# A change to a kernel

A Trainium2 kernel in raw Bass. Each change is traced through the code before it is run; then its result is given, and at the end why.

## The inputs

From the reference program:

~~~python
kernel_name = 'mk_conv_seq_d2_conv_nchw256_r2_9fb0ec'
_drawn_inputs = setup_inputs
def setup_inputs(seed: int=0):
    np.random.seed(seed)
    _w = jnp.asarray
    def _rec_inputs():
        import jax
        import jax.numpy as jnp
        _gk = jax.random.key(seed)
        x = 7.22e-05 + 1 * jax.random.normal(jax.random.fold_in(_gk, 1), (8, 128, 32, 32), jnp.float32)
        return x
    x = _rec_inputs()
    def _L0_conv_setup():
        import jax, jax.numpy as jnp
        import numpy as np
        C = 128
        C_BAR = C // 8
        key = jax.random.key(seed)
        ks = jax.random.split(key, 8)
        B, H, W = (8, 32, 32)
        s = lambda fan_in: 1.0 / np.sqrt(fan_in)
        x = jax.random.normal(ks[0], (B, C, H, W), dtype=jnp.float32)
        Wf = jax.random.normal(ks[1], (C_BAR, C), dtype=jnp.float32) * s(C)
        bf = jax.random.normal(ks[2], (C_BAR,), dtype=jnp.float32) * 0.01
        Wg = jax.random.normal(ks[3], (C_BAR, C), dtype=jnp.float32) * s(C)
        bg = jax.random.normal(ks[4], (C_BAR,), dtype=jnp.float32) * 0.01
        Wh = jax.random.normal(ks[5], (C, C), dtype=jnp.float32) * s(C)
        bh = jax.random.normal(ks[6], (C,), dtype=jnp.float32) * 0.01
        gamma = jnp.full((1,), 0.5, dtype=jnp.float32)
        return {'x': x, 'Wf': Wf, 'bf': bf, 'Wg': Wg, 'bg': bg, 'Wh': Wh, 'bh': bh, 'gamma': gamma}
    _L0_conv_all = _L0_conv_setup()
    _L0_conv_in = {k: v for k, v in _L0_conv_all.items() if k in ('Wf', 'bf', 'Wg', 'bg', 'Wh', 'bh', 'gamma')}
    del _L0_conv_all
    def _L1_conv_setup():
        import jax, jax.numpy as jnp
        import numpy as np
        NUM_GROUPS = 32
        NUM_FEATURES = 128
        EPS = 1e-05
        key = jax.random.key(seed)
        x = jax.random.normal(key, (32, NUM_FEATURES, 32, 32), dtype=jnp.float32)
        gamma = jnp.ones((NUM_FEATURES,), jnp.float32)
        beta = jnp.zeros((NUM_FEATURES,), jnp.float32)
        return {'x': x, 'gamma': gamma, 'beta': beta}
    _L1_conv_all = _L1_conv_setup()
    _L1_conv_in = {k: v for k, v in _L1_conv_all.items() if k in ('gamma', 'beta')}
    del _L1_conv_all
    return {'x': x, 'L0_conv_Wf': _L0_conv_in['Wf'], 'L0_conv_bf': _L0_conv_in['bf'], 'L0_conv_Wg': _L0_conv_in['Wg'], 'L0_conv_bg': _L0_conv_in['bg'], 'L0_conv_Wh': _L0_conv_in['Wh'], 'L0_conv_bh': _L0_conv_in['bh'], 'L0_conv_gamma': _L0_conv_in['gamma'], 'L1_conv_gamma': _L1_conv_in['gamma'], 'L1_conv_beta': _L1_conv_in['beta']}
def setup_inputs(seed=0):
    import zlib
    import numpy as np
    out = dict(_drawn_inputs(seed))
    spreads = {'L1_conv_gamma': (1.0, 0.2), 'L1_conv_beta': (0.0, 0.1)}
    factors = {'L0_conv_bf': 5.102, 'L0_conv_bg': 8.0, 'L0_conv_bh': 3.777}
    for name, (base, spread) in spreads.items():
        noise = np.random.default_rng([zlib.crc32(name.encode()), seed]).standard_normal(out[name].shape)
        drawn = base * np.exp(spread * noise) if base else spread * noise
        out[name] = jnp.asarray(drawn.astype(out[name].dtype))
    for name, factor in factors.items():
        out[name] = (out[name] * factor).astype(out[name].dtype)
    return out
~~~

## The kernel

This version passes the check below. Parts that the changes do not touch are left out, as marked.

~~~python
from contextlib import ExitStack
import numpy as np
import concourse.bass as bass
from concourse import mybir
F32 = mybir.dt.float32
F32R = mybir.dt.float32r
BF16 = mybir.dt.bfloat16
U32 = mybir.dt.uint32
ALU = mybir.AluOpType
ACT = mybir.ActivationFunctionType
# ... lines 11 to 32 stand in the diff
        def ps(name, shape):
# ... lines 34 to 54 stand in the diff
        squares = sb("squares", [P, N])
        yT = sb("yT", [P, T, 2 * P], F32R)
        gram_high = sb("gram_high", [P, P])
        gram_rows = sb("gram_rows", [P, P])
        sums = sb("sums", [P, H, B])
# ... lines 60 to 78 left out
        scl = sb("scl", [P, B])
        msc = sb("msc", [P, B])
        minv = sb("minv", [P, B])
        shf = sb("shf", [P, B])
        s_ps = [ps(f"s_ps{i}", [P, N]) for i in range(2)]
        o_ps = ps("o_ps", [P, N])
        w_ps = ps("w_ps", [P, N])
        head_in = [sem("head_in0"), sem("head_in1")]
        x_in = [None] + [sem(f"x_in{b}") for b in range(1, B)]
        table_in = sem("table_in")
        wfg_in = sem("wfg_in")
        const_in = sem("const_in")
# ... lines 91 to 102 stand in the diff
        max_ready = sem("max_ready")
        exp_done = sem("exp_done")
        rinv_ready = sem("rinv_ready")
        high_ready = sem("high_ready")
        low_ready = sem("low_ready")
        vh_ready = sem("vh_ready")
# ... lines 109 to 115 stand in the diff
        nsq_ready = sem("nsq_ready")
        rnorm_ready = sem("rnorm_ready")
        yT_made = sem("yT_made")
        yT_high = sem("yT_high")
        yT_ready = sem("yT_ready")
        gram_made = sem("gram_made")
        gram_half = sem("gram_half")
        gram_scaled = sem("gram_scaled")
        gram_turned = sem("gram_turned")
        gram_added = sem("gram_added")
# ... lines 126 to 136 left out
        v_out = sem("v_out")
        a_head = sem("a_head")
        a_out = sem("a_out")
# ... lines 140 to 199 stand in the diff
                                            ALU.max).then_inc(nsq_ready, 1)
                else:
                    pool.wait_ge(sq_ready, L + 2)
                    nc.gpsimd.tensor_scalar(nsq[:, L:B], last_sq[:, 0:1], last_sq[:, 1:2], NORM_FLOOR ** 2,
                                            ALU.add, ALU.max).then_inc(nsq_ready, 1)
# ... lines 205 to 210 stand in the diff
                nc.gpsimd.tensor_tensor(inv[:, g], var[:, g], mhalf[:, g], ALU.pow).then_inc(inv_ready, 1)
        @block.scalar
        def _(act):
            act.dma_start(wd[:, 0:WHT], wide[:, 0:WHT]).then_inc(wfg_in, 16)
# ... lines 215 to 282 stand in the diff
            for h in range(H):
                act.wait_ge(yT_made, L + 1 + h)
                nc.scalar.activation(yT[:, h * TH:(h + 1) * TH, 0:P],
                                     s_ps[h][:, halves[0]].rearrange("p (t c) -> p t c", c=P),
# ... lines 287 to 336 stand in the diff
            def scale_gram(b, product):
                dve.wait_ge(gram_made, b + 1)
                dve.wait_ge(rnorm_ready, b + 1)
                nc.vector.tensor_scalar(gram_high[:, :], product[:, 0:P], rnorm[:, b:b + 1], 0.5,
                                        ALU.mult, ALU.mult).then_inc(gram_half, 1)
                dve.wait_ge(gram_half, b + 1)
                nc.vector.scalar_tensor_tensor(gram_rows[:, :], product[:, P:2 * P], rnorm[:, b:b + 1],
                                               gram_high[:, :], ALU.mult, ALU.add).then_inc(gram_scaled, 1)
            def add_gram(b, turned):
                dve.wait_ge(gram_turned, b + 1)
# ... lines 347 to 411 stand in the diff
                                    ALU.add).then_inc(sums_ready, 1)
            dve.wait_ge(y_ready, H * B)
            nc.vector.tensor_tensor(stats[:, 0:B], sums[:, 0, :], sums[:, 1, :], ALU.add).then_inc(sums_ready, 1)
            add_gram(L, o_ps[:, BANK:BANK + P])
# ... lines 416 to 420 left out
            dve.wait_ge(gram_added, B + 1)
            step(nc.vector.tensor_scalar(half_mean[:, :], half_cos[:, :], 1.0 / B, None, ALU.mult))
            dve.wait_ge(half_turned, 1)
            step(nc.vector.scalar_tensor_tensor(cos[:, :], s_ps[0][:, BANK:BANK + P], 1.0 / B, half_mean[:, :],
                                                ALU.mult, ALU.add))
            step(nc.vector.scalar_tensor_tensor(nabs[:, :], cos[:, :], -1.0, cos[:, :], ALU.mult, ALU.min))
            step(nc.vector.max(top[:, :], nabs[:, :]))
            step(nc.vector.max_index(top_at[:, :], top[:, :], nabs[:, :]))
            iota = wd[:, IOTA:IOTA + P].rearrange("p (a c) -> p a c", a=1).to_broadcast([P, PARTNERS, P])
# ... lines 430 to 432 left out
            nc.vector.tensor_scalar(shares[:, :], stats[:, :], 1.0 / ((PARTNERS + 1) * N), None,
                                    ALU.mult).then_inc(sums_ready, 1)
            dve.wait_ge(member_T, 1)
            nc.vector.tensor_copy(memberT[:, :], w_ps[:, 0:P]).then_inc(memberT_ready, 1)
            dve.wait_ge(mom_made, 1)
            step(nc.vector.tensor_copy(mean[:, :], o_ps[:, 0:B]))
            step(nc.vector.tensor_tensor(msq[:, :], mean[:, :], mean[:, :], ALU.mult))
            nc.vector.scalar_tensor_tensor(var[:, :], o_ps[:, B:2 * B], GN_EPS, msq[:, :], ALU.add,
                                           ALU.subtract).then_inc(var_ready, 1)
            step(nc.vector.tensor_scalar(msc[:, :], mean[:, :], wd[:, GNG:GNG + 1], -1.0, ALU.mult, ALU.mult))
            for n, g in enumerate(GROUPS):
                dve.wait_ge(inv_ready, n + 1)
                nc.vector.tensor_scalar(scl[:, g], inv[:, g], wd[:, GNG:GNG + 1], None,
                                        ALU.mult).then_inc(scale_ready, 1)
                if n == 0:
                    nc.vector.tensor_scalar(shf[:, g], msc[:, g], inv[:, g], wd[:, GNB:GNB + 1], ALU.mult,
                                            ALU.add).then_inc(shift_ready, 1)
                else:
                    step(nc.vector.tensor_tensor(minv[:, g], inv[:, g], msc[:, g], ALU.mult))
                    nc.vector.tensor_scalar(shf[:, g], minv[:, g], wd[:, GNB:GNB + 1], None,
                                            ALU.add).then_inc(shift_ready, 1)
# ... lines 454 to 464 stand in the diff
            def keep_warm(to):
# ... lines 466 to 503 stand in the diff
                                               source[:, t * P:(t + 1) * P], ident)
                return last
            def gram(to, tiles):
                for t in tiles:
                    last = nc.tensor.matmul(to[:, 0:2 * P], yT[:, t, 0:P], yT[:, t, :], start=(t == 0),
                                            stop=(t == T - 1))
                return last
# ... lines 511 to 590 stand in the diff
            last.then_inc(gram_made, 1)
            turn_gram(L, o_ps[:, BANK:BANK + P])
            pe.wait_ge(gram_added, B + 1)
            nc.tensor.transpose(s_ps[0][:, BANK:BANK + P], half_cos[:, :], ident).then_inc(half_turned, 1)
            pe.wait_ge(ident_ready, 1)
            nc.tensor.matmul(w_ps[:, 0:P], ident_b[:, :], ident_b[:, :], start=True, stop=False)
            pe.wait_ge(partners_ready, 1)
            for k in range(PARTNERS):
                last = nc.tensor.matmul(w_ps[:, 0:P], partner[:, k, :], ident_b[:, :], start=False,
                                        stop=(k == PARTNERS - 1))
            last.then_inc(member_T, 1)
            pe.wait_ge(memberT_ready, 1)
            pe.wait_ge(sums_ready, 3)
            nc.tensor.matmul(o_ps[:, 0:2 * B], memberT[:, :], shares[:, :], start=True, stop=True).then_inc(mom_made, 1)
def kernel(x, L0_conv_Wf, L0_conv_bf, L0_conv_Wg, L0_conv_bg, L0_conv_Wh, L0_conv_bh, L0_conv_gamma,
# ... lines 606 to 609 left out
    a = {k: np.asarray(v) for k, v in locals().items() if k.startswith(("x", "L"))}
    B, C, Hh, Ww = a["x"].shape
    CB = a["L0_conv_Wf"].shape[0]
    wide = np.zeros((P, WIDE), f32)
    wide[:, WFG:WFG + P] = np.concatenate([a["L0_conv_Wf"].T] * 4 + [a["L0_conv_Wg"].T] * 4, axis=1)
# ... lines 615 to 618 left out
    wide[:, BFG] = np.concatenate([a["L0_conv_bf"]] * 4 + [a["L0_conv_bg"]] * 4)
    low = np.repeat(np.array([0, 1, 0, 1, 0, 0, 1, 1], f32), CB)
    wide[:, NMASK] = np.where(low > 0, f32(-1), f32(0))
    wide[:, GAMMA] = a["L0_conv_gamma"][0]
    wide[:, GNG] = a["L1_conv_gamma"]
    wide[:, GNB] = a["L1_conv_beta"]
    arrays = {"x_dram": np.ascontiguousarray(a["x"].reshape(B, C, Hh * Ww)), "wide_dram": wide}
    nc = bacc.Bacc("TRN2", target_bir_lowering=False, num_devices=1)
    args = [nc.dram_tensor(k, v.shape, F32, kind="ExternalInput").ap() for k, v in arrays.items()]
    args.append(nc.dram_tensor("out_dram", (B, C, Hh * Ww), F32, kind="ExternalOutput").ap())
    build(nc, *args)
    r = run_bass_kernel_spmd(nc, [arrays], core_ids=[0])
    return r.results[0]["out_dram"].reshape(B, C, Hh, Ww)
~~~

## The check

Each version is built for the chip and then run in the instruction-level simulator with its race detector on. The run must end, and the outputs must be finite and agree with the reference within bounds. A version can fail by a data race, a semaphore race, a deadlock, NaN or inf, wrong values, a read of memory that it has not written, or a refusal by the build. The simulator fills memory that was never written with NaN and refuses most reads of bytes that still belong to an earlier tile. The race detector takes semaphore waits and drains, with what follows from them, as order. Queue order serves between TensorE's matmuls and transposes, except in the row-tile case below; on another engine it does not order a compute instruction's write after an earlier compute instruction's read, whatever the distance. It also counts as data races, when nothing orders them, two engines on one PSUM bank and 32-partition quadrant, reads included; two matmuls from different row tiles of one tiling mode into one bank and quadrant; and two Pool instructions in which different Q7 cores both read or both write the same 16 partitions, the cores being counted from each operand's start partition. A wait on an engine's compute instruction covers its earlier compute instructions. Most reads of SBUF or PSUM bytes last written under another tensor's name are refused, padding included.

## Change 1, to the kernel above

~~~diff
--- before.py
+++ after.py
@@ -11,22 +11,39 @@
 AX_X = mybir.AxisListType.X
 P = 128
 BANK = 512
-AHEAD = 3
+AHEAD = 4
 SCALED = 2
-SPLIT = (3, 7)
+PROBS = 6
+PARTS = 5
 PARTNERS = 3
 NORM_FLOOR = 1e-12
 GN_EPS = 1e-5
 WARM_UPS = 8
 WFG, BFG, NMASK, GAMMA, GNG, GNB, WHT = 0, 128, 129, 130, 131, 132, 133
 BH, IDENT, IOTA, WIDE = WHT + 128, WHT + 256, WHT + 384, WHT + 512
+WHOLE_FIRST = (0, 1, 2, 4)
+WHOLE_LATER = (0, 4)
+SCORED_FIRST = (3, 4, 6, 7, 9, 10, 11, 12)
 def build(nc, x, wide, out):
     B, C, N = x.shape
     T = N // P
     H = N // BANK
     KP = 4 * 16
-    assert C == P and H == 2 and T == 8 and B % 2 == 0 and B >= 4
-    assert all(SCALED <= t < T for t in SPLIT)
+    TH = T // H
+    L = B - 1
+    TILES = T * B
+    assert C == P and H == 2 and T == 8 and B >= 3
+    def is_split(n):
+        return n % T not in (WHOLE_FIRST if n < T else WHOLE_LATER)
+    SPLIT_TILES = [n for n in range(TILES) if is_split(n)]
+    WHOLE_TILES = [n for n in range(TILES) if not is_split(n)]
+    split_at = {n: i for i, n in enumerate(SPLIT_TILES)}
+    whole_at = {n: i for i, n in enumerate(WHOLE_TILES)}
+    def scored_before(b, t):
+        return min(SCORED_FIRST[t] if b == 0 else T * b + t + AHEAD + 1, TILES)
+    def newly_scored(b, t):
+        before = SCORED_FIRST[0] if b == 0 and t == 0 else scored_before(*divmod(T * b + t - 1, T))
+        return range(before, scored_before(b, t))
     with ExitStack() as ctx:
         def sb(name, shape, dt=F32):
             return ctx.enter_context(nc.sbuf_tensor(name, shape, dt))
@@ -34,21 +51,20 @@
             return ctx.enter_context(nc.psum_tensor(name, shape, F32))
         def sem(name):
             return ctx.enter_context(nc.semaphore(name))
-        x_all = sb("x_all", [P, B, N])
-        y_all = sb("y_all", [P, B, N])
+        xy = sb("xy", [P, B, N])
         wd = sb("wd", [P, WIDE])
         warm = sb("warm", [P, BANK], BF16)
-        fg32 = sb("fg32", [P, N])
+        low_bias = sb("low_bias", [P, 1])
         fg_neg = sb("fg_neg", [P, N], F32R)
-        f_parts = [sb(f"f_parts{i}", [P, N], F32R) for i in range(2)]
-        g_parts = [sb(f"g_parts{i}", [P, N], F32R) for i in range(2)]
+        fg_parts = [sb(f"fg_parts{i}", [P, N], F32R) for i in range(2)]
+        g_rows = [sb(f"g_rows{i}", [P, N], F32R) for i in range(2)]
         values = [sb(f"values{i}", [P, T, P]) for i in range(2)]
-        probs = [sb(f"probs{i}", [P, N]) for i in range(T)]
+        probs = [sb(f"probs{i}", [P, N]) for i in range(PROBS)]
         vnorm = [sb(f"vnorm{i}", [P, P]) for i in range(T)]
-        probs_high = [sb(f"probs_high{i}", [P, N], F32R) for i in range(len(SPLIT))]
-        probs_low = [sb(f"probs_low{i}", [P, N], F32R) for i in range(len(SPLIT))]
-        v_high = [sb(f"v_high{i}", [P, P], F32R) for i in range(len(SPLIT))]
-        v_low = [sb(f"v_low{i}", [P, P], F32R) for i in range(len(SPLIT))]
+        probs_high = [sb(f"probs_high{i}", [P, N], F32R) for i in range(PARTS)]
+        probs_low = [sb(f"probs_low{i}", [P, N], F32R) for i in range(PARTS)]
+        v_high = [sb(f"v_high{i}", [P, P], F32R) for i in range(T)]
+        v_low = [sb(f"v_low{i}", [P, P], F32R) for i in range(T)]
         nmax = sb("nmax", [P, T])
         rsum = sb("rsum", [P, T])
         rinv = sb("rinv", [P, T])
@@ -91,12 +107,12 @@
         warm_set = sem("warm_set")
         halves_set = sem("halves_set")
         zeros_set = sem("zeros_set")
+        bias_ready = sem("bias_ready")
         fg_proj = sem("fg_proj")
-        fg_copied = sem("fg_copied")
         neg_ready = sem("neg_ready")
-        g_ready = sem("g_ready")
-        f_head = sem("f_head")
-        f_ready = sem("f_ready")
+        parts_ready = sem("parts_ready")
+        g_head = sem("g_head")
+        g_moved = [sem("g_moved0"), sem("g_moved1")]
         v_proj = sem("v_proj")
         v_ready = sem("v_ready")
         scores = sem("scores")
@@ -109,7 +125,7 @@
         vl_ready = sem("vl_ready")
         vn_ready = sem("vn_ready")
         first_half = sem("first_half")
-        probs_used = sem("probs_used")
+        attended = sem("attended")
         y_ready = sem("y_ready")
         sq_ready = sem("sq_ready")
         sums_ready = sem("sums_ready")
@@ -140,60 +156,47 @@
         stored = sem("stored")
         ident = wd[:, IDENT:IDENT + P]
         halves = [slice(h * BANK, (h + 1) * BANK) for h in range(H)]
-        TH = T // H
-        L = B - 1
+        f_rows, g_part_rows = slice(0, KP), slice(KP, P)
         ACT_IMAGES = [b for b in range(B) if b % 3 == 2]
         VEC_IMAGES = [b for b in range(1, B) if b % 3 != 2]
         GROUPS = [slice(0, 1), slice(1, 3), slice(3, B)]
         def shifts_for(b):
             return next(n for n, g in enumerate(GROUPS) if b < g.stop) + 1
-        WHOLE = [t for t in range(T) if t not in SPLIT]
-        def ahead(b, t, par):
-            return (b, t, par) if t < T else (b + 1, t - T, 1 - par)
-        def split_count(b, t):
-            return len(SPLIT) * b + SPLIT.index(t) + 1
-        def whole_count(b, t):
-            return len(WHOLE) * b + WHOLE.index(t) + 1
-        def run_stages(stage):
-            for b in range(B):
-                stage(b, b % 2, first=b == 0, previous=b > 0, turn=b > 1, project=b < L)
         block = ctx.enter_context(nc.Block())
         @block.sync
         def _(sp):
             for h in range(H):
-                sp.dma_start(x_all[:, 0, halves[h]], x[0][:, halves[h]]).then_inc(head_in[h], 16)
+                sp.dma_start(xy[:, 0, halves[h]], x[0][:, halves[h]]).then_inc(head_in[h], 16)
             for b in range(1, B):
                 if b == 2:
                     sp.wait_ge(const_in, 16)
-                sp.dma_start(x_all[:, b, :], x[b]).then_inc(x_in[b], 16)
+                sp.dma_start(xy[:, b, :], x[b]).then_inc(x_in[b], 16)
+            for b in range(1, B):
+                for h in range(H):
+                    sp.wait_ge(parts_ready, H * b + h + 1)
+                    sp.dma_start(g_rows[b % 2][f_rows, halves[h]].bitcast(F32),
+                                 fg_parts[b % 2][g_part_rows, halves[h]].bitcast(F32)).then_inc(g_moved[h], 16)
             sp.wait_ge(v_out, 1)
-            sp.dma_start(out[0][:, halves[0]], y_all[:, 0, halves[0]]).then_inc(stored, 16)
+            sp.dma_start(out[0][:, halves[0]], xy[:, 0, halves[0]]).then_inc(stored, 16)
             sp.wait_ge(a_head, 1)
-            sp.dma_start(out[0][:, halves[1]], y_all[:, 0, halves[1]]).then_inc(stored, 16)
+            sp.dma_start(out[0][:, halves[1]], xy[:, 0, halves[1]]).then_inc(stored, 16)
             for n, b in enumerate(VEC_IMAGES):
                 sp.wait_ge(v_out, n + 2)
-                sp.dma_start(out[b], y_all[:, b, :]).then_inc(stored, 16)
+                sp.dma_start(out[b], xy[:, b, :]).then_inc(stored, 16)
             sp.wait_ge(stored, 16 * (B + 1))
         @block.gpsimd
         def _(pool):
             nc.gpsimd.memset(mhalf[:, :], -0.5).then_inc(halves_set, 1)
+            for i in range(2):
+                nc.gpsimd.memset(g_rows[i][g_part_rows, :].bitcast(F32), 0.0).then_inc(zeros_set, 1)
             pool.wait_ge(halves_set, 1)
-            def parts_f(b):
-                for h in range(H):
-                    pool.wait_ge(neg_ready, H * b + h + 1)
-                    if b >= 2:
-                        pool.wait_ge(scores, T * (b - 1))
-                    nc.gpsimd.tensor_tensor(f_parts[b % 2][0:KP, halves[h]], fg32[0:KP, halves[h]],
-                                            fg_neg[0:KP, halves[h]].bitcast(F32), ALU.add).then_inc(f_ready, 1)
-            pool.wait_ge(neg_ready, H)
-            pool.wait_ge(zeros_set, 4)
-            nc.gpsimd.tensor_tensor(f_parts[0][0:KP, halves[1]], fg32[0:KP, halves[1]],
-                                    fg_neg[0:KP, halves[1]].bitcast(F32), ALU.add).then_inc(f_ready, 1)
-            for b in range(B):
-                if b == 0:
-                    parts_f(1)
-                if b + 2 < B:
-                    parts_f(b + 2)
+            def low_part(n):
+                i = split_at[n]
+                pool.wait_ge(high_ready, i + 1)
+                nc.gpsimd.tensor_tensor(probs_low[i % PARTS][:, :], probs[n % PROBS][:, :],
+                                        probs_high[i % PARTS][:, :].bitcast(F32),
+                                        ALU.subtract).then_inc(low_ready, 1)
+            def invert_norm(b):
                 if b < L:
                     pool.wait_ge(sq_ready, b + 1)
                     nc.gpsimd.tensor_scalar(nsq[:, b:b + 1], stats[:, b + B:b + B + 1], NORM_FLOOR ** 2, None,
@@ -205,6 +208,12 @@
                 pool.wait_ge(nsq_ready, b + 1)
                 nc.gpsimd.tensor_tensor(rnorm[:, b:b + 1], nsq[:, b:b + 1], mhalf[:, 0:1],
                                         ALU.pow).then_inc(rnorm_ready, 1)
+            for n in SPLIT_TILES:
+                low_part(n)
+                b, t = divmod(n, T)
+                if b > 0 and t == 5:
+                    invert_norm(b - 1)
+            invert_norm(L)
             pool.wait_ge(table_in, 1)
             pool.wait_ge(var_ready, 1)
             for g in GROUPS:
@@ -215,68 +224,65 @@
             act.dma_start(wd[:, WHT:WIDE], wide[:, WHT:WIDE]).then_inc(const_in, 16)
             act.wait_ge(halves_set, 1)
             nc.scalar.activation(inv[:, 0:1], mhalf[:, 0:1], ACT.Exp).then_inc(table_in, 1)
-            def copy_fg(b, h):
+            def negate_high(b, h):
                 act.wait_ge(fg_proj, H * b + h + 1)
-                nc.scalar.activation(fg32[:, halves[h]], w_ps[:, halves[h]], ACT.Identity,
-                                     bias=wd[:, BFG:BFG + 1]).then_inc(fg_copied, 1)
-                act.wait_ge(fg_copied, H * b + h + 1)
-                nc.scalar.activation(fg_neg[:, halves[h]], fg32[:, halves[h]], ACT.Copy,
-                                     scale=wd[:, NMASK:NMASK + 1]).then_inc(neg_ready, 1)
-            def exp(b, t, par, fresh=False):
-                act.wait_ge(max_ready, T * b + t + 1)
-                if not fresh:
-                    act.wait_ge(probs_used, T * (b - 1) + t + 1)
-                nc.scalar.activation(probs[t][:, :], s_ps[t % 2][:, :], ACT.Exp, bias=nmax[:, t:t + 1],
-                                     accum_out=rsum[:, t:t + 1]).then_inc(exp_done, 1)
-            def high_part(b, t, par):
-                act.wait_ge(exp_done, T * b + t + 1)
-                nc.scalar.activation(probs_high[SPLIT.index(t)][:, :], probs[t][:, :],
+                if b > 0:
+                    act.wait_ge(parts_ready, H * (b - 1) + h + 1)
+                nc.scalar.activation(fg_neg[:, halves[h]], w_ps[:, halves[h]], ACT.Identity,
+                                     bias=low_bias[:, 0:1], scale=wd[:, NMASK:NMASK + 1]).then_inc(neg_ready, 1)
+            def exp(n):
+                act.wait_ge(max_ready, n + 1)
+                if n >= PROBS:
+                    act.wait_ge(attended, n - PROBS + 1)
+                nc.scalar.activation(probs[n % PROBS][:, :], s_ps[n % 2][:, :], ACT.Exp,
+                                     bias=nmax[:, n % T:n % T + 1],
+                                     accum_out=rsum[:, n % T:n % T + 1]).then_inc(exp_done, 1)
+            def high_part(n):
+                i = split_at[n]
+                act.wait_ge(exp_done, n + 1)
+                if i >= PARTS:
+                    act.wait_ge(attended, SPLIT_TILES[i - PARTS] + 1)
+                nc.scalar.activation(probs_high[i % PARTS][:, :], probs[n % PROBS][:, :],
                                      ACT.Copy).then_inc(high_ready, 1)
-            def scale_values(b, t, par, fresh=False):
-                act.wait_ge(rinv_ready, T * b + t + 1)
-                if t == WHOLE[0] or fresh:
-                    act.wait_ge(v_ready, H * b + 1)
-                if t == next(w for w in WHOLE if w >= TH):
-                    act.wait_ge(v_ready, H * b + 2)
-                if not fresh:
-                    act.wait_ge(probs_used, T * (b - 1) + t + 1)
-                nc.scalar.activation(vnorm[t][:, :], values[par][:, t, :], ACT.Copy,
+            def scale_values(n):
+                b, t = divmod(n, T)
+                act.wait_ge(rinv_ready, n + 1)
+                act.wait_ge(v_ready, H * b + t // TH + 1)
+                if b > 0:
+                    act.wait_ge(attended, n - T + 1)
+                nc.scalar.activation(vnorm[t][:, :], values[b % 2][:, t, :], ACT.Copy,
                                      scale=rinv[:, t:t + 1]).then_inc(vn_ready, 1)
-            def stage(b, par, first, previous, turn, project):
+            act.wait_ge(wfg_in, 16)
+            act.wait_ge(bias_ready, 1)
+            for h in range(H):
+                negate_high(0, h)
+            exp(0)
+            exp(1)
+            scale_values(0)
+            exp(2)
+            scale_values(1)
+            for b in range(B):
                 for t in range(T):
-                    if project or t + AHEAD < T:
-                        exp(*ahead(b, t + AHEAD, par), fresh=first and t + AHEAD < T)
-                    if (project or t + SCALED < T) and (t + SCALED) % T in WHOLE:
-                        scale_values(*ahead(b, t + SCALED, par), fresh=first and t + SCALED < T)
-                    if (project or t + AHEAD < T) and (t + AHEAD) % T in SPLIT:
-                        high_part(*ahead(b, t + AHEAD, par))
-                    if t == 0 and previous:
+                    if t < 2 and b < L:
+                        negate_high(b + 1, t)
+                    for n in newly_scored(b, t):
+                        exp(n)
+                        if is_split(n):
+                            high_part(n)
+                    n = T * b + t + SCALED
+                    if n < TILES and not is_split(n):
+                        scale_values(n)
+                    if t == 0 and b > 0:
                         act.wait_ge(y_ready, H * b)
-                        nc.scalar.activation(squares[:, :], y_all[:, b - 1, :], ACT.Square,
+                        nc.scalar.activation(squares[:, :], xy[:, b - 1, :], ACT.Square,
                                              accum_out=stats[:, b - 1 + B:b + B]).then_inc(sq_ready, 1)
-                    if t == 1 and project:
-                        act.wait_ge(g_ready, H * (b + 1))
-                        if first:
-                            act.wait_ge(f_head, 1)
-                        act.wait_ge(f_ready, H * b + 1)
-                        copy_fg(b + 1, 0)
-                    if t == 2 and project:
-                        copy_fg(b + 1, 1)
-                    if t == 3 and previous:
+                    if t == 2 and b > 0:
                         act.wait_ge(yT_made, b)
                         nc.scalar.activation(yT[:, :, 0:P], w_ps[:, :].rearrange("p (t c) -> p t c", c=P),
                                              ACT.Copy).then_inc(yT_high, 1)
-            act.wait_ge(wfg_in, 16)
-            for h in range(H):
-                copy_fg(0, h)
-            for t in range(AHEAD):
-                exp(0, t, 0, fresh=True)
-                if t > 0:
-                    scale_values(0, t - 1, 0, fresh=True)
-            run_stages(stage)
             def square(h):
                 act.wait_ge(y_ready, H * L + 1 + h)
-                nc.scalar.activation(squares[:, halves[h]], y_all[:, L, halves[h]], ACT.Square,
+                nc.scalar.activation(squares[:, halves[h]], xy[:, L, halves[h]], ACT.Square,
                                      accum_out=last_sq[:, h:h + 1]).then_inc(sq_ready, 1)
             square(0)
             act.wait_ge(gram_made, L)
@@ -287,50 +293,50 @@
                                      ACT.Copy).then_inc(yT_high, 1)
             square(1)
             act.wait_ge(shift_ready, 1)
-            nc.scalar.activation(y_all[:, 0, halves[1]], y_all[:, 0, halves[1]], ACT.Identity, bias=shf[:, 0:1],
+            nc.scalar.activation(xy[:, 0, halves[1]], xy[:, 0, halves[1]], ACT.Identity, bias=shf[:, 0:1],
                                  scale=scl[:, 0:1]).then_inc(a_head, 1)
             for n, b in enumerate(ACT_IMAGES):
                 act.wait_ge(shift_ready, shifts_for(b))
-                nc.scalar.activation(y_all[:, b, :], y_all[:, b, :], ACT.Identity, bias=shf[:, b:b + 1],
+                nc.scalar.activation(xy[:, b, :], xy[:, b, :], ACT.Identity, bias=shf[:, b:b + 1],
                                      scale=scl[:, b:b + 1]).then_inc(a_out, 1)
                 act.wait_ge(a_out, n + 1)
-                act.dma_start(out[b], y_all[:, b, :]).then_inc(stored, 16)
+                act.dma_start(out[b], xy[:, b, :]).then_inc(stored, 16)
         @block.vector
         def _(dve):
-            def row_max(b, t, par):
-                dve.wait_ge(scores, T * b + t + 1)
-                nc.vector.reduce_max(nmax[:, t:t + 1], s_ps[t % 2][:, :], AX_X, negate=True).then_inc(max_ready, 1)
-            def invert_sum(b, t, par):
-                dve.wait_ge(exp_done, b * T + t + 1)
-                nc.vector.reciprocal(rinv[:, t:t + 1], rsum[:, t:t + 1]).then_inc(rinv_ready, 1)
-            def split_parts(b, t, par):
-                n = SPLIT.index(t)
-                dve.wait_ge(rinv_ready, b * T + t + 1)
-                nc.vector.tensor_scalar(v_high[n][:, :], values[par][:, t, :], rinv[:, t:t + 1], None,
+            def row_max(n):
+                dve.wait_ge(scores, n + 1)
+                nc.vector.reduce_max(nmax[:, n % T:n % T + 1], s_ps[n % 2][:, :], AX_X,
+                                     negate=True).then_inc(max_ready, 1)
+            def invert_sum(n):
+                dve.wait_ge(exp_done, n + 1)
+                nc.vector.reciprocal(rinv[:, n % T:n % T + 1], rsum[:, n % T:n % T + 1]).then_inc(rinv_ready, 1)
+            def split_values(n):
+                b, t = divmod(n, T)
+                dve.wait_ge(rinv_ready, n + 1)
+                dve.wait_ge(v_ready, H * b + t // TH + 1)
+                nc.vector.tensor_scalar(v_high[t][:, :], values[b % 2][:, t, :], rinv[:, t:t + 1], None,
                                         ALU.mult).then_inc(vh_ready, 1)
-                dve.wait_ge(high_ready, split_count(b, t))
-                nc.vector.tensor_tensor(probs_low[n][:, :], probs[t][:, :], probs_high[n][:, :].bitcast(F32),
-                                        ALU.subtract).then_inc(low_ready, 1)
-                dve.wait_ge(vh_ready, split_count(b, t))
-                nc.vector.scalar_tensor_tensor(v_low[n][:, :], values[par][:, t, :], rinv[:, t:t + 1],
-                                               v_high[n][:, :].bitcast(F32), ALU.mult,
+                dve.wait_ge(vh_ready, split_at[n] + 1)
+                nc.vector.scalar_tensor_tensor(v_low[t][:, :], values[b % 2][:, t, :], rinv[:, t:t + 1],
+                                               v_high[t][:, :].bitcast(F32), ALU.mult,
                                                ALU.subtract).then_inc(vl_ready, 1)
-            def parts(to, rows, columns, done):
-                nc.vector.tensor_tensor(to[0:KP, columns], fg32[rows, columns], fg_neg[rows, columns].bitcast(F32),
-                                        ALU.add).then_inc(done, 1)
-            f_rows, g_rows = slice(0, KP), slice(KP, P)
-            def add_value_bias(b, par, h, source):
+            def parts(to, rows, h, done):
+                nc.vector.scalar_tensor_tensor(to, w_ps[rows, halves[h]], wd[rows, BFG:BFG + 1],
+                                               fg_neg[rows, halves[h]].bitcast(F32), ALU.add,
+                                               ALU.add).then_inc(done, 1)
+            def make_parts(b, h):
+                dve.wait_ge(neg_ready, H * b + h + 1)
+                parts(fg_parts[b % 2][:, halves[h]], slice(0, P), h, parts_ready)
+            def add_value_bias(b, h, source):
                 dve.wait_ge(v_proj, H * b + h + 1)
                 bias = wd[:, BH:BH + P].rearrange("p (a c) -> p a c", a=1).to_broadcast([P, TH, P])
-                nc.vector.tensor_tensor(values[par][:, h * TH:(h + 1) * TH, :],
+                nc.vector.tensor_tensor(values[b % 2][:, h * TH:(h + 1) * TH, :],
                                         source[:, halves[h]].rearrange("p (t c) -> p t c", c=P),
                                         bias, ALU.add).then_inc(v_ready, 1)
-            def residual(b):
-                dve.wait_ge(probs_used, T * (b + 1))
-                for h in range(H):
-                    nc.vector.scalar_tensor_tensor(y_all[:, b, halves[h]], o_ps[:, halves[h]], wd[:, GAMMA:GAMMA + 1],
-                                                   x_all[:, b, halves[h]], ALU.mult, ALU.add,
-                                                   accum_out=sums[:, h, b:b + 1]).then_inc(y_ready, 1)
+            def residual(b, h):
+                nc.vector.scalar_tensor_tensor(xy[:, b, halves[h]], o_ps[:, halves[h]], wd[:, GAMMA:GAMMA + 1],
+                                               xy[:, b, halves[h]], ALU.mult, ALU.add,
+                                               accum_out=sums[:, h, b:b + 1]).then_inc(y_ready, 1)
             def low_part(tiles, source):
                 nc.vector.tensor_tensor(yT[:, tiles, P:2 * P], source.rearrange("p (t c) -> p t c", c=P),
                                         yT[:, tiles, 0:P].bitcast(F32), ALU.subtract).then_inc(yT_ready, 1)
@@ -347,65 +353,61 @@
                 dve.wait_ge(gram_added, b + 1)
                 nc.vector.scalar_tensor_tensor(half_cos[:, :], turned, rnorm[:, b:b + 1], half_cos[:, :],
                                                ALU.mult, ALU.add).then_inc(gram_added, 1)
-            def stage(b, par, first, previous, turn, project):
-                for t in range(T):
-                    if t == 2 and turn:
-                        add_gram(b - 2, w_ps[:, BANK:BANK + P])
-                    if project or t + AHEAD < T:
-                        row_max(*ahead(b, t + AHEAD, par))
-                    if project or t + SCALED < T:
-                        invert_sum(*ahead(b, t + SCALED, par))
-                    if t in (4, 5) and previous:
-                        h = t - 4
-                        dve.wait_ge(yT_high, b)
-                        low_part(slice(h * TH, (h + 1) * TH), w_ps[:, halves[h]])
-                    if t == 6 and project:
-                        add_value_bias(b + 1, 1 - par, 0, w_ps)
-                    if t == T - 1 and project:
-                        residual(b)
-                    if (project or t + SCALED < T) and (t + SCALED) % T in SPLIT:
-                        split_parts(*ahead(b, t + SCALED, par))
-                    if t == 0 and turn:
-                        scale_gram(b - 2, w_ps)
-                    if t == 0 and previous:
-                        add_value_bias(b, par, 1, w_ps)
-                    if t in (2, 3) and project:
-                        dve.wait_ge(neg_ready, H * (b + 1) + t - 1)
-                        parts(g_parts[1 - par], g_rows, halves[t - 2], g_ready)
             nc.vector.memset(warm[:, :], 0.0).then_inc(warm_set, 1)
-            for i in range(2):
-                nc.vector.memset(f_parts[i][KP:P, :].bitcast(F32), 0.0).then_inc(zeros_set, 1)
-                nc.vector.memset(g_parts[i][KP:P, :].bitcast(F32), 0.0).then_inc(zeros_set, 1)
             nc.vector.memset(half_cos[:, :], 0.0).then_inc(gram_added, 1)
             dve.wait_ge(wfg_in, 16)
+            nc.vector.tensor_tensor(low_bias[:, :], wd[:, BFG:BFG + 1], wd[:, NMASK:NMASK + 1],
+                                    ALU.mult).then_inc(bias_ready, 1)
             for h in range(H):
                 dve.wait_ge(neg_ready, h + 1)
-                parts(g_parts[0], g_rows, halves[h], g_ready)
+                parts(g_rows[0][f_rows, halves[h]], g_part_rows, h, g_head)
                 if h == 0:
-                    parts(f_parts[0], f_rows, halves[0], f_head)
+                    make_parts(0, 0)
             dve.wait_ge(const_in, 16)
-            for h in range(H):
-                add_value_bias(0, 0, h, o_ps)
-            for t in range(2):
-                row_max(0, t, 0)
-            invert_sum(0, 0, 0)
-            row_max(0, 2, 0)
-            invert_sum(0, 1, 0)
+            add_value_bias(0, 0, o_ps)
+            row_max(0)
+            add_value_bias(0, 1, o_ps)
+            row_max(1)
+            invert_sum(0)
+            make_parts(0, 1)
+            row_max(2)
+            invert_sum(1)
             nc.vector.tensor_copy(ident_b[:, :], ident).then_inc(ident_ready, 1)
-            run_stages(stage)
+            for b in range(B):
+                for t in range(T):
+                    if t == 0 and b > 0:
+                        dve.wait_ge(attended, T * b)
+                        for h in range(H):
+                            residual(b - 1, h)
+                    if t in (1, 2) and b < L:
+                        make_parts(b + 1, t - 1)
+                    if t in (5, 6) and b < L:
+                        add_value_bias(b + 1, t - 5, w_ps)
+                    for n in newly_scored(b, t):
+                        row_max(n)
+                    n = T * b + t + SCALED
+                    if n < TILES:
+                        invert_sum(n)
+                        if is_split(n):
+                            split_values(n)
+                    if t == 0 and b > 1:
+                        add_gram(b - 2, w_ps[:, BANK:BANK + P])
+                    if t == 3 and b > 0:
+                        dve.wait_ge(yT_high, b)
+                        for h in range(H):
+                            low_part(slice(h * TH, (h + 1) * TH), w_ps[:, halves[h]])
+                    if t == 7 and b > 0:
+                        scale_gram(b - 1, w_ps)
             for h in range(H):
                 if h == 0:
                     dve.wait_ge(first_half, 1)
                 else:
-                    dve.wait_ge(probs_used, T * B)
-                nc.vector.scalar_tensor_tensor(y_all[:, L, halves[h]], o_ps[:, halves[h]], wd[:, GAMMA:GAMMA + 1],
-                                               x_all[:, L, halves[h]], ALU.mult, ALU.add,
-                                               accum_out=sums[:, h, L:L + 1]).then_inc(y_ready, 1)
-            scale_gram(L - 1, w_ps)
+                    dve.wait_ge(attended, TILES)
+                residual(L, h)
+            add_gram(L - 1, w_ps[:, BANK:BANK + P])
             for h in range(H):
                 dve.wait_ge(yT_high, L + 1 + h)
                 low_part(slice(h * TH, (h + 1) * TH), s_ps[h][:, halves[0]])
-            add_gram(L - 1, w_ps[:, BANK:BANK + P])
             scale_gram(L, o_ps)
             dve.wait_ge(sq_ready, L + 2)
             nc.vector.tensor_tensor(stats[:, 2 * B - 1:2 * B], last_sq[:, 0:1], last_sq[:, 1:2],
@@ -454,11 +456,11 @@
                 dve.wait_ge(scale_ready, n + 1)
                 dve.wait_ge(shift_ready, n + 1)
                 if n == 0:
-                    nc.vector.tensor_scalar(y_all[:, 0, halves[0]], y_all[:, 0, halves[0]], scl[:, 0:1], shf[:, 0:1],
+                    nc.vector.tensor_scalar(xy[:, 0, halves[0]], xy[:, 0, halves[0]], scl[:, 0:1], shf[:, 0:1],
                                             ALU.mult, ALU.add).then_inc(v_out, 1)
                 for b in VEC_IMAGES:
                     if shifts_for(b) == n + 1:
-                        nc.vector.tensor_scalar(y_all[:, b, :], y_all[:, b, :], scl[:, b:b + 1], shf[:, b:b + 1],
+                        nc.vector.tensor_scalar(xy[:, b, :], xy[:, b, :], scl[:, b:b + 1], shf[:, b:b + 1],
                                                 ALU.mult, ALU.add).then_inc(v_out, 1)
         @block.tensor
         def _(pe):
@@ -466,38 +468,47 @@
                 for _ in range(WARM_UPS):
                     nc.tensor.matmul(to[:, halves[0]], warm[:, 0:P], warm[:, :], start=True, stop=True)
             def project_fg(b, h):
-                return nc.tensor.matmul(w_ps[:, halves[h]], wd[:, WFG:WFG + P], x_all[:, b, halves[h]],
-                                        start=True, stop=True)
-            def project_values(source, to, h):
+                nc.tensor.matmul(w_ps[:, halves[h]], wd[:, WFG:WFG + P], xy[:, b, halves[h]],
+                                 start=True, stop=True).then_inc(fg_proj, 1)
+            def project_values(b, to, h):
                 for t in range(h * TH, (h + 1) * TH):
-                    last = nc.tensor.matmul(to[:, t * P:(t + 1) * P], source[:, t * P:(t + 1) * P],
+                    last = nc.tensor.matmul(to[:, t * P:(t + 1) * P], xy[:, b, t * P:(t + 1) * P],
                                             wd[:, WHT:WHT + P], start=True, stop=True)
                 last.then_inc(v_proj, 1)
-            def score(t, par):
+            def score(n):
+                b, t = divmod(n, T)
+                if n >= 2:
+                    pe.wait_ge(exp_done, n - 1)
+                if t == 0 and b > 0:
+                    pe.wait_ge(g_moved[0], 16 * b)
+                    pe.wait_ge(g_moved[1], 16 * b)
+                if t % TH == 0:
+                    pe.wait_ge(parts_ready, H * b + t // TH + 1)
                 for h in halves:
-                    last = nc.tensor.matmul(s_ps[t % 2][:, h], f_parts[par][:, t * P:(t + 1) * P],
-                                            g_parts[par][:, h], start=True, stop=True)
+                    last = nc.tensor.matmul(s_ps[n % 2][:, h], fg_parts[b % 2][:, t * P:(t + 1) * P],
+                                            g_rows[b % 2][:, h], start=True, stop=True)
                 last.then_inc(scores, 1)
-            def attend(b, t, after=None, halves_apart=False):
-                if t in SPLIT:
-                    pe.wait_ge(vl_ready, split_count(b, t))
+            def attend(n):
+                b, t = divmod(n, T)
+                if is_split(n):
+                    i = split_at[n]
+                    pe.wait_ge(vl_ready, i + 1)
+                    pe.wait_ge(low_ready, i + 1)
+                    high, low = probs_high[i % PARTS], probs_low[i % PARTS]
+                    products = [(v_high[t], high), (v_low[t], high), (v_high[t], low)]
                 else:
-                    pe.wait_ge(vn_ready, whole_count(b, t))
+                    pe.wait_ge(vn_ready, whole_at[n] + 1)
+                    products = [(vnorm[t], probs[n % PROBS])]
                 for h in range(H):
-                    if after is not None:
-                        pe.wait_ge(y_ready, H * (after - 1) + h + 1)
-                    if t in SPLIT:
-                        n = SPLIT.index(t)
-                        products = [(v_high[n], probs_high[n]), (v_low[n], probs_high[n]), (v_high[n], probs_low[n])]
-                    else:
-                        products = [(vnorm[t], probs[t])]
-                    for n, (weights, rows) in enumerate(products):
+                    if t == 0 and b > 0:
+                        pe.wait_ge(y_ready, H * (b - 1) + h + 1)
+                    for k, (weights, rows) in enumerate(products):
                         last = nc.tensor.matmul(o_ps[:, halves[h]], weights[:, :], rows[:, halves[h]],
-                                                start=(t == 0 and n == 0),
-                                                stop=(t == T - 1 and n == len(products) - 1))
-                    if h == 0 and halves_apart:
+                                                start=(t == 0 and k == 0),
+                                                stop=(t == T - 1 and k == len(products) - 1))
+                    if h == 0 and n == TILES - 1:
                         last.then_inc(first_half, 1)
-                last.then_inc(probs_used, 1)
+                last.then_inc(attended, 1)
             def transposes(source, to, tiles, first=0):
                 for t in tiles:
                     last = nc.tensor.transpose(to[:, (t - first) * P:(t - first + 1) * P],
@@ -511,80 +522,67 @@
             def turn_gram(b, to):
                 pe.wait_ge(gram_scaled, b + 1)
                 nc.tensor.transpose(to, gram_rows[:, :], ident).then_inc(gram_turned, 1)
-            def stage(b, par, first, previous, turn, project):
-                for t in range(T):
-                    if project or t + AHEAD < T:
-                        pe.wait_ge(exp_done, T * b + t + AHEAD - 1)
-                        if t + AHEAD == T:
-                            pe.wait_ge(g_ready, H * (b + 2))
-                            pe.wait_ge(f_ready, H * b + 2)
-                        if t + AHEAD == TH:
-                            pe.wait_ge(f_ready, H * b + 1)
-                        _, tile, its_par = ahead(b, t + AHEAD, par)
-                        score(tile, its_par)
-                    if t == 4 and previous:
-                        if project:
-                            pe.wait_ge(fg_copied, H * (b + 2))
-                        transposes(y_all[:, b - 1, :], w_ps, range(TH, T)).then_inc(yT_made, 1)
-                    if first and t == 0:
-                        pe.wait_ge(v_ready, H)
-                    attend(b, t, b if t == 0 and previous else None,
-                           halves_apart=not project and t == T - 1)
-                    if t == 1 and project and not first:
-                        if turn:
-                            pe.wait_ge(gram_scaled, b - 1)
-                        pe.wait_ge(x_in[b + 1], 16)
-                        project_fg(b + 1, 0).then_inc(fg_proj, 1)
-                    if t == 1 and previous:
-                        pe.wait_ge(v_ready, H * (b + 1))
-                    if t == 1 and turn:
-                        turn_gram(b - 2, w_ps[:, BANK:BANK + P])
-                    if t == 2 and project and not first:
-                        if turn:
-                            pe.wait_ge(gram_added, b)
-                        project_fg(b + 1, 1).then_inc(fg_proj, 1)
-                    if t == 3 and previous:
-                        if project:
-                            pe.wait_ge(fg_copied, H * (b + 1) + 1)
-                        else:
-                            pe.wait_ge(gram_added, b)
-                        transposes(y_all[:, b - 1, :], w_ps, range(TH))
-                    if t in (5, 6) and project:
-                        if previous:
-                            pe.wait_ge(yT_ready, H * (b - 1) + t - 4)
-                        else:
-                            pe.wait_ge(fg_copied, 2 * H)
-                        project_values(x_all[:, b + 1, :], w_ps, t - 5)
-                if previous:
-                    if project:
-                        pe.wait_ge(v_ready, H * (b + 1) + 1)
-                    pe.wait_ge(yT_ready, H * b)
-                    gram(w_ps, range(T)).then_inc(gram_made, 1)
+            def next_fg(b, h):
+                pe.wait_ge(x_in[b + 1], 16)
+                if b == 0:
+                    pe.wait_ge(parts_ready, h + 1)
+                    pe.wait_ge(g_head, h + 1)
+                elif b == 1:
+                    pe.wait_ge(v_ready, H * b + h + 1)
+                elif h == 0:
+                    pe.wait_ge(gram_scaled, b - 1)
+                else:
+                    pe.wait_ge(gram_added, b)
+                project_fg(b + 1, h)
+            def turn_y(b):
+                if b < L:
+                    pe.wait_ge(parts_ready, H * (b + 2))
+                else:
+                    pe.wait_ge(gram_added, b)
+                transposes(xy[:, b - 1, :], w_ps, range(T)).then_inc(yT_made, 1)
+            def next_values(b, h):
+                if b == 0:
+                    pe.wait_ge(parts_ready, H + h + 1)
+                else:
+                    pe.wait_ge(yT_ready, H * (b - 1) + h + 1)
+                project_values(b + 1, w_ps, h)
             pe.wait_ge(warm_set, 1)
             keep_warm(o_ps)
             pe.wait_ge(wfg_in, 16)
             for h in range(H):
                 pe.wait_ge(head_in[h], 16)
-                project_fg(0, h).then_inc(fg_proj, 1)
+                project_fg(0, h)
             pe.wait_ge(const_in, 16)
             for h in range(H):
-                project_values(x_all[:, 0, :], o_ps, h)
-            pe.wait_ge(zeros_set, 4)
-            pe.wait_ge(g_ready, H)
-            pe.wait_ge(f_head, 1)
-            score(0, 0)
-            score(1, 0)
-            pe.wait_ge(x_in[1], 16)
-            pe.wait_ge(fg_copied, H)
-            for h in range(H):
-                project_fg(1, h).then_inc(fg_proj, 1)
-            pe.wait_ge(exp_done, 1)
-            score(2, 0)
-            run_stages(stage)
+                project_values(0, o_ps, h)
+            pe.wait_ge(zeros_set, 2)
+            pe.wait_ge(g_head, H)
+            for n in range(SCORED_FIRST[0]):
+                score(n)
+            pe.wait_ge(v_ready, H)
+            for b in range(B):
+                for t in range(T):
+                    for n in newly_scored(b, t):
+                        score(n)
+                    if t < 2 and b < L:
+                        next_fg(b, t)
+                    attend(T * b + t)
+                    if t == 2 and b > 0:
+                        turn_y(b)
+                    if t in (4, 5) and b < L:
+                        next_values(b, t - 4)
+                    if t == 6 and b > 0:
+                        if b < L:
+                            pe.wait_ge(v_ready, H * (b + 1) + 1)
+                        pe.wait_ge(yT_ready, H * b)
+                        gram(w_ps, range(T)).then_inc(gram_made, 1)
+                    if t == 7 and b > 0:
+                        if b < L:
+                            pe.wait_ge(v_ready, H * (b + 2))
+                        turn_gram(b - 1, w_ps[:, BANK:BANK + P])
             for h in range(H):
                 pe.wait_ge(y_ready, H * L + 1 + h)
-                transposes(y_all[:, L, :], s_ps[h], range(h * TH, (h + 1) * TH), first=h * TH).then_inc(yT_made, 1)
-            turn_gram(L - 1, w_ps[:, BANK:BANK + P])
+                transposes(xy[:, L, :], s_ps[h], range(h * TH, (h + 1) * TH), first=h * TH).then_inc(yT_made, 1)
             for h in range(H):
                 pe.wait_ge(yT_ready, H * L + 1 + h)
                 last = gram(o_ps, range(h * TH, (h + 1) * TH))
~~~

### Trace

1. The hunks, in order.
- Constants: `AHEAD` 4, `PROBS` 6, `PARTS` 5, tiles numbered n = 0..63, split tiles 3, 5, 6, 7, 9, 10, 11, 13, ...
- Buffers: `xy` replaces `x_all` and `y_all`; `low_bias`, `fg_parts`, `g_rows` are new; rings `probs` (6), `probs_high`/`probs_low` (5), `v_high`/`v_low` (8).
- Semaphores: `bias_ready`, `parts_ready`, `g_head`, `g_moved[h]`, `attended`.
- SP: SBUF-to-SBUF DMAs from `fg_parts` rows 64:128 to `g_rows` rows 0:64.
- Pool: two memsets of `g_rows[i][64:128]`; `low_part`; `invert_norm` interleaved.
- ACT: `negate_high` reads `w_ps`; new loop.
- DVE: `parts` reads `w_ps`; `residual` works in place; new loop.
- PE: `score`, `attend`, `next_fg`, `turn_y`, `next_values`; gram at t = 6, its turn at t = 7.

2. Space and operands. The changed large buffers go from about 134 KiB to about 120 KiB per partition, so SBUF use shrinks. `parts` has one PSUM input, and its pointer scalar and `fg_neg` start on the same partition (0 or 64). Pool touches only SBUF. The new DMA is bitcast to F32 on both sides, so SP is asked for no cast. Whether the build accepts DMA-written bytes as a float32r matmul operand, the Trainium skill does not say.

3. The head of the Pool queue:
`nc.gpsimd.memset(mhalf[:, :], -0.5).then_inc(halves_set, 1)`
`nc.gpsimd.memset(g_rows[i][g_part_rows, :].bitcast(F32), 0.0)` for i = 0, 1
`pool.wait_ge(halves_set, 1)`
The declaration of `mhalf` is left out. It is paired with `nsq[:, b:b + 1]` to give `rnorm`, a per-partition scalar for 128-row products, so it spans partitions 0..127. Counted from start partition 0, core 4 writes partitions 64..79, core 5 80..95, core 6 96..111, core 7 112..127. `g_part_rows` is `slice(64, 128)`; counted from start partition 64, core 0 writes 64..79, core 1 80..95, and so on. Does anything order the first memset before the second? The wait on `halves_set` stands after the loop, not before it. The Trainium skill, GPSIMD Engine Reference, states that consecutive Pool instructions are no barrier between the Q7 cores. So core 4 and core 0 both write partitions 64..79 in two unordered Pool instructions, which is the case the check lists as a data race; its wording names partitions, not tensors. The pair is the first two instructions of the queue and exists on every schedule.

4. Neighbours of those memsets. The two `g_rows` memsets share start partition 64, so the same cores write the same partitions. `low_part(3)` writes from partition 0, but it waits `high_ready` 1, behind `exp(3)`, `score(3)` and `pe.wait_ge(zeros_set, 2)`: ordered.

5. The schedule. `newly_scored(0, t)` gives none, {3}, {4, 5}, {6}, {7, 8}, {9}, {10}, {11}; `(1, 0)` gives range(12, 13); from there n = 8b + t + 4; `(7, 3)` gives 63 and later trips are empty. Each tile is scored once, in order, so the counts n + 1 on `scores`, `max_ready`, `exp_done` name the right tile.

6. `g_rows` and `g_moved`. Image 0: DVE writes rows 0:64 and PE waits `g_head` 2. Image 1: the DMAs wait `parts_ready` 3 and 4; `score(8)` waits 16 on each semaphore. Can DMA b + 1 fill the count for b? It needs `parts_ready` 2b + 3, behind `project_fg(b + 1, 0)` in PE stage b, and PE passed the `16 * b` waits in stage b − 1, t = 4. One DMA is in flight per semaphore. The same chain through `fg_proj` puts the scores and the DMA of image b − 1 before `make_parts(b + 1, h)` rewrites that `fg_parts` slot.

7. Values. `low_bias` = bias × mask, so `fg_neg` = −round(proj + bias) on low rows and 0 elsewhere; `parts` adds proj + bias + `fg_neg`, as before. Rows 64:128 of `fg_parts` are now finite G parts, multiplied by the zero rows of `g_rows`. `score(4)` waits `parts_ready` 2 for columns 512 onward.

8. Rings. `exp(6)` rewrites `probs[0]` after `attended` 1; `exp(63)` waits 58, attend(57), slot 3 in both. A split attend waits `low_ready`, which covers Pool's read. `high_part(10)`, i = 5, waits `attended` 4, tile 3, slot 0; Pool's write of `probs_low[0]` follows `high_ready` 6. `v_high[t]`, `rinv`, `rsum` of tile n − 8 are released because `exp(n)` follows attend(n − 6). `score(n)` waits `exp_done` n − 1, and that exp followed `row_max(n - 2)` on the same `s_ps`.

9. `w_ps` per stage. t = 0, 1: `next_fg(0, h)` waits `parts_ready` and `g_head` h + 1; b = 1 waits `v_ready` 3, 4; b = 2 waits `gram_scaled` 1 (bank 0, `scale_gram(0)`) and `gram_added` 2 (memset plus `add_gram(0)`, bank 1). ACT reads bank h, then DVE after `neg_ready`. t = 2: `turn_y` waits `parts_ready` 2(b + 2), or `gram_added` 7 for b = 7, which is `add_gram(5)`. ACT copies both banks, DVE follows `yT_high`. t = 4, 5 wait `yT_ready` per bank (b = 0: `parts_ready` 3, 4); for b < 7, t = 6 writes bank 0 after `v_ready` 2b + 3 and t = 7 writes bank 1 after `v_ready` 2b + 4. No bank holds two engines unordered.

10. `xy` in place. `residual(b - 1, h)` waits `attended` 8b, later on PE than both projections that read image b − 1. The square and the transposes come behind `y_ready`. The store waits are unchanged.

11. Cycles? ACT's `negate_high(b + 1, 1)` needs `next_fg`, which needs `add_gram(b - 2)` at DVE t = 0; ahead of it stand `residual(b - 1, h)` for both h, `row_max(8b + 4)`, `invert_sum(8b + 2)` and `split_values(8b + 2)`, all fed by earlier steps. ACT's `yT_made` wait at t = 2 follows `scale_values(8b + 4)`, and PE's attend(8b + 2) needs nothing later. `scale_gram(b - 1)` at t = 7 needs `rnorm_ready` b, given after `low_part(8b + 5)`, whose exp runs at t = 1. `high_part(17)` in stage (1, 5) waits attend(10) of stage (1, 2). Every wait points backwards.

12. Weighing. Steps 4 to 11 close on printed waits. Step 2 leaves one open question about the build, with no printed rule behind it. Step 3 is certain on every schedule and sits at the very start of the Pool queue. The forecast is a data race between the `mhalf` memset and the first `g_rows` memset, different Q7 cores writing partitions 64..127.

Verdict before the run: it fails with a data race (chance of passing: 14 in 100).

### Result

The version failed with a data race.

~~~text
RaceCondition: Serialization hazard (Pool instruction with Q7 core 4 writing SBUF partitions 64-79 then Pool instruction with Q7 core 0 writing SBUF partitions 64-79): the earlier instruction is Pool instruction #5 and engine Pool is only synchronized with Pool instructions through #4 when the current instruction issues; two Q7 cores both reading, or both writing, the same 16 SBUF partitions at the same time can corrupt data and hang the Pool engine (seen on trn2 hardware). Make the Pool engine wait for the earlier instruction's completion before it issues the current one.
Earlier instruction:
I-107 :  PL Memset out=[dt.float32@mhalf_set:[[8, 128], [1, 8]]] mode=Const constant=3204448256  update:S[halves_set]++1
Current instruction:
I-108 :  PL Memset out=[dt.float32@g_rows0_set+65536:[[1024, 64], [1, 1024]]] mode=Const constant=0  update:S[zeros_set]++1
~~~

## Trying a fix

Step 3 found this fault: Pool instruction #5 is the `mhalf` memset, core 4 on partitions 64-79, and the current one is the `g_rows0` memset, core 0 there. A repair must put the `halves_set` wait between them; moving the printed wait above the loop does so.

~~~diff
--- before.py
+++ after.py
@@ -188,7 +188,7 @@
         def _(pool):
             nc.gpsimd.memset(mhalf[:, :], -0.5).then_inc(halves_set, 1)
+            pool.wait_ge(halves_set, 1)
             for i in range(2):
                 nc.gpsimd.memset(g_rows[i][g_part_rows, :].bitcast(F32), 0.0).then_inc(zeros_set, 1)
-            pool.wait_ge(halves_set, 1)
             def low_part(n):
                 i = split_at[n]
~~~

The wait now completes the `mhalf` memset before either `g_rows` memset issues, and it still covers Pool's later reads of `mhalf`. The two later memsets share start partition 64, and `low_part(3)` follows them through `zeros_set` 2 and `high_ready` 1. No count or space changes, and the wait depends only on the preceding memset, so it adds no cycle. The remaining risk is a fault later in the large rewrite that this early stop hid; the printed waits on its rings and banks appear to close. Chance of passing: 87 in 100.

The patched version passed the check.

The run confirms that the patched version passes; it was not run on a chip. The patch cures the fault and keeps every part of the change; it gives up only the overlap of the `mhalf` memset with the `g_rows` memsets. The first try's "must put" is too strong: a `g_rows` memset over all 128 partitions, starting at 0, would give each partition group the same core in both instructions. VectorE would then also have to wait on `zeros_set` before it writes rows 0:64 of `g_rows[0]`, since nothing printed orders those writes after a Pool memset of the same bytes.

## Why change 1 failed

The deciding rule comes from the check and the message: two Q7 cores must not both write the same 16 partitions unordered, even in different tensors. Before the change, `pool.wait_ge(halves_set, 1)` followed the `mhalf` memset directly, and the zeroing ran on VectorE, so no second Pool memset stood in front of the wait.

The message says that such an overlap can corrupt data and hang the Pool engine, seen on trn2 hardware.

The trace in hindsight. Step 3 decided it. It inferred the left-out shape of `mhalf`; the message confirms 128 partitions. Its phrase "the first two instructions of the queue" is false as a count: the message numbers the earlier one Pool instruction #5. They are the first two in the Pool block's code.

Step 2's doubt is settled for the build: the version reached the simulator, and the patched version passed with the DMA into `g_rows` kept. Step 4's chain through `pe.wait_ge(zeros_set, 2)` holds: the patched version has no other order between the `g_rows` memsets and `low_part(3)`. Step 9's `gram_added` counts stand on printed lines: the `half_cos` memset and `add_gram`. No second fault showed.

To carry over. When a change adds or moves a Pool compute instruction, or moves a wait on the Pool queue, compare the start partitions of its operands with those of the other Pool instructions that no wait orders against it. Where different cores would both write (or both read) the same 16 partitions, check that the later instruction waits for the earlier one's completion, directly or through a chain of waits on other engines, even for different tensors.
